# A change to a kernel

A Trainium2 kernel in raw Bass. Each change is traced through the code before it is run; then its result is given, and at the end why.

## The inputs

The reference program's inputs, by name, type and shape:

~~~text
x: float32 [16, 64, 512]
ctx_4096: float32 [16, 64, 512]
pos_BxS2: int32 [16, 64]
mask_BxSxS2_ik0: int32 [16, 64, 64]
mask_1x1xSxS2_ff0: float32 [1, 1, 64, 64]
g_xattn: float32 [2]
g_ffn: float32 [2]
L0_xattn_Wq: float32 [512, 4096]
L0_xattn_Wk: float32 [512, 1024]
L0_xattn_Wv: float32 [512, 1024]
L0_xattn_Wo: float32 [4096, 512]
L0_ffn_gate_w: float32 [16, 512]
L0_ffn_u: float32 [896, 512]
L0_ffn_g: float32 [896, 512]
L0_ffn_d: float32 [512, 896]
L1_xattn_Wq: float32 [4096, 512]
L1_xattn_Wk: float32 [1024, 512]
L1_xattn_Wv: float32 [1024, 512]
L1_xattn_Wo: float32 [512, 4096]
L1_xattn_q_norm_w: float32 [128]
L1_xattn_k_norm_w: float32 [128]
L1_ffn_A: float32 [4, 16, 512]
L1_ffn_B: float32 [4, 512, 16]
L1_ffn_Wr: float32 [4, 512]
~~~

## The kernel

This version passes the check below. Parts that the changes do not touch are left out, as marked.

~~~python
from contextlib import ExitStack
import concourse.bass as bass
import numpy as np
from concourse import mybir
P = 128
B, S, E = 16, 64, 512
T = B * S
NT = T // P
KC = E // P
H, G, D = 32, 8, 128
J = H // G
GB = 4
NB = G // GB
BW = GB * D
HALF = T // 2
PAIRS = NT // 2
JS = J * S
SC = PAIRS * JS
QB = 32
NQ = SC // QB
MAX_POS, THETA = 512, 10000.0
NX, INTER = 16, 56
FI = NX * INTER
# ... lines 24 to 29 stand in the diff
EPS = 1e-5
Q_SCALE = float(1.0 / np.sqrt(D))
MASKED = -1.0e30
BIG = 3.0e38
TAKEN, NO_MATCH = 3.3e38, 3.2e38
F32 = mybir.dt.float32
FR = mybir.dt.float32r
I32 = mybir.dt.int32
ALU = mybir.AluOpType
ACT = mybir.ActivationFunctionType
AX = mybir.AxisListType.X
def rope_constants():
    inv = np.float32(1.0) / np.float32(THETA) ** (np.arange(0, D, 2, dtype=np.float32) / np.float32(D))
# ... lines 43 to 49 stand in the diff
    class Stage:
        def __init__(self, name, again=None, earlier=None):
            self.name, self.made, self.earlier = name, again.made if again else {}, earlier or {}
        def __getitem__(self, what):
            if what not in self.made:
                self.made[what] = stack.enter_context(nc.semaphore(f"{self.name}_{what}"))
# ... lines 56 to 58 left out
    def alloc(where, *buffers):
        return [where.enter_context(nc.sbuf_tensor(n, shape, dt)) for n, shape, dt in buffers]
    with stack:
        ps_q = [stack.enter_context(nc.psum_tensor(f"ps_q{i}", [P, 512], F32)) for i in range(2)]
        ps_s = stack.enter_context(nc.psum_tensor("ps_s", [P, SC], F32))
        ps_b = [stack.enter_context(nc.psum_tensor(f"ps_b{i}", [P, 512], F32)) for i in range(4)]
        ps_h = [ps_s[:, 0:512], ps_s[:, 512:1024]]
# ... lines 66 to 68 left out
        hT_hi, hT_lo = alloc(stack, ("hT_hi", [P, KC, T], FR), ("hT_lo", [P, KC, T], FR))
        with ExitStack() as a:
            wo_last_b1, = alloc(a, ("wo_last_b1", [P, 2, E], FR))
        (cos_q, sin_q, ident, ones, gates_in, gates, eps_ln, eps_rms, zero_b, ln_buf, ln_stats_sb, ln_mv,
         ln_sd_sb, ln_rs_sb) = alloc(
            stack, ("cos_q", [P, T], F32), ("sin_q", [P, T], F32), ("ident", [P, P], F32), ("ones", [P, P], F32),
            ("gates_in", [P, 4], F32), ("gates", [P, 4], F32), ("eps_ln", [P, 1], F32), ("eps_rms", [P, 1], F32),
# ... lines 76 to 82 stand in the diff
        pair = lambda *parts: [f for f in zip(*parts)]
        with ExitStack() as a:
            kw_first = alloc(a, ("kw_raw0", [P, KC, BW], F32), ("kw_hi0", [P, KC, BW], FR), ("kw_lo0", [P, KC, BW], FR))
# ... lines 86 to 93 stand in the diff
            _, l_lg, l_top, l_rep, l_ex, l_sum, l_rec, l_m, mT = alloc(
                a, ("pad_lora", [P, KC, J * D], F32), ("l_lg", [P, NT, 8], F32), ("l_top", [P, NT, 8], F32), ("l_rep", [P, NT, 8], F32),
                ("l_ex", [P, NT, LX], F32), ("l_sum", [P, NT], F32), ("l_rec", [P, NT], F32),
                ("l_m", [P, NT, LX, LR], F32), ("mT", [P, NT // 2, P], F32))
        alloc(stack, ("region_first", [P, 3 * KC * BW], F32))
        with ExitStack() as here:
# ... lines 100 to 106 left out
            with ExitStack() as a:
                c_raw, = alloc(a, ("c_raw", [P, KC, T], F32))
            kT_st, = alloc(here, ("kT_st", [P, GB, T], F32))
            with ExitStack() as a:
                rope_rows, = alloc(a, ("rope_rows", [P, NT, 2 * D], F32))
# ... lines 112 to 123 stand in the diff
                a, ("a_raw", [P, KC, P], F32), ("b_raw", [P, LO], F32), ("a_mean", [P, P], F32), ("gate_l", [P, 1], F32))
        alloc(stack, ("region_second", [P, 4 * KC * P + 4 * FH + FI], F32))
        with ExitStack() as a:
            u_raw, = alloc(a, ("u_raw", [P, KC, FI], F32))
        with ExitStack() as here:
# ... lines 129 to 133 left out
            with ExitStack() as a:
                wo_last_b0, = alloc(a, ("wo_last_b0", [P, 2, E], FR))
            r_t, r_s, r_q, r_pad, s_sb, p_sb = alloc(
                here, ("r_t", [P, SC // 2], F32), ("r_s", [P, NQ], F32),
                ("r_q", [P, NQ], F32), ("r_pad", [P, SC // 2 - 2 * NQ], F32), ("s_sb", [P, SC], F32), ("p_sb", [P, SC], F32))
# ... lines 139 to 160 stand in the diff
        att_signals = {"wq_in": 16 * G, "wo_in": 16 * G, "k_in0": 16 * G, "k_in1": 16 * G, "v_in": 32 * G, "mask_in": 16,
                       "wq_hi": J * G, "wq_lo": J * G, "wo_hi": J * G, "wo_lo": J * G}
        for per_unit, names in ((1, "scored s_turned s_masked mx_part s_max s_shifted p_exp sm_part sm_all p_rec "
                                    "p_normed p_turned p_hi p_lo"),
# ... lines 165 to 168 left out
        att = [Stage("att")]
        att.append(Stage("att", att[0], att_signals))
        lns = [Stage("ln")]
        for n in range(1, 4):
            lns.append(Stage("ln", lns[0], {k: n * v for k, v in ln_signals.items()}))
        moe, lora = Stage("moe"), Stage("lora")
# ... lines 175 to 178 left out
        def wide(t, inner):
            return t.unsqueeze(2).to_broadcast([t.shape[0], t.shape[1], inner])
        def three(dst, l_hi, l_lo, r_hi, r_lo, first, last):
            nc.tensor.matmul(dst, l_hi, r_hi, start=first, stop=False)
            nc.tensor.matmul(dst, l_hi, r_lo, start=False, stop=False)
            return nc.tensor.matmul(dst, l_lo, r_hi, start=False, stop=last)
# ... lines 185 to 193 left out
        def ln_sd(act, c, h, parts=HALVES):
            act.wait_ge(*c("moments", parts[h][1]))
            own = slice(*parts[h])
            nc.scalar.activation(ln_sd_sb[:, own], ln_mv[:, own, 1], ACT.Sqrt, bias=eps_ln[:, 0:1]).then_inc(c["sd"], 1)
        def ln_rs(dve, c, h, parts=HALVES):
            dve.wait_ge(*c("sd", h + 1))
            own = slice(*parts[h])
            nc.vector.reciprocal(ln_rs_sb[:, own], ln_sd_sb[:, own]).then_inc(c["rs"], 1)
        def ln_rs_act(act, c, h, parts=HALVES):
            act.wait_ge(*c("moments", parts[h][1]))
            own = slice(*parts[h])
            nc.scalar.activation(ln_sd_sb[:, own], ln_mv[:, own, 1], ACT.Ln, bias=eps_ln[:, 0:1]).then_inc(c["sd"], 1)
            act.wait_ge(*c("sd", h + 1))
            nc.scalar.activation(ln_rs_sb[:, own], ln_sd_sb[:, own], ACT.Exp, bias=zero_b[:, 0:1], scale=-0.5).then_inc(c["rs"], 1)
        def ln_norm(dve, c, i):
# ... lines 209 to 212 left out
            nc.vector.tensor_scalar(ln_buf[:, i % 2, :], x_sb[:, i, :], ln_mv[:, i, 0:1], ln_rs_sb[:, i:i + 1],
                                    ALU.subtract, ALU.mult).then_inc(c["normed"], 1)
        def ln_turn(pe, c, i):
            pe.wait_ge(*c("normed", i + 1))
            if i >= 2:
                pe.wait_ge(*c("lo", i - 1))
            for k in range(KC):
                last = nc.tensor.transpose(ps_h[i % 2][:, k * P:(k + 1) * P], ln_buf[:, i % 2, k * P:(k + 1) * P], ident[:, :])
            last.then_inc(c["transposed"], 1)
        def ln_high(act, c, i):
            act.wait_ge(*c("transposed", i + 1))
            nc.scalar.activation(hT_hi[:, :, i * P:(i + 1) * P], ps_h[i % 2].rearrange("p (k t) -> p k t", k=KC),
                                 ACT.Copy).then_inc(c["hi"], 1)
        def ln_low(dve, c, i):
            dve.wait_ge(*c("hi", i + 1))
            nc.vector.tensor_tensor(hT_lo[:, :, i * P:(i + 1) * P], ps_h[i % 2].rearrange("p (k t) -> p k t", k=KC),
                                    hT_hi[:, :, i * P:(i + 1) * P].bitcast(F32), ALU.subtract).then_inc(c["lo"], 1)
# ... lines 230 to 270 left out
        def prep_dve(dve):
# ... lines 272 to 282 left out
            for m in range(2 * KC):
# ... lines 284 to 289 left out
                own = slice(half * HALF, (half + 1) * HALF)
                nc.vector.tensor_tensor(cT_lo[:, k, own], c_raw[:, k, own], cT_hi[:, k, own].bitcast(F32), ALU.subtract).then_inc(c["ctx_lo"], 1)
        def prep_act(act):
# ... lines 293 to 296 left out
            for m in range(2 * KC):
# ... lines 298 to 302 left out
                own = slice(half * HALF, (half + 1) * HALF)
# ... lines 304 to 327 left out
        def kv_sync_spill(sp, n):
            c = kv
            kind, lay, cb = BLOCKS[n]
            own = slice(cb * GB, (cb + 1) * GB)
# ... lines 332 to 335 left out
            elif kind == "k":
                for half in range(2):
                    tok = slice(half * HALF, (half + 1) * HALF)
# ... lines 339 to 405 left out
        def kv_pe(pe):
# ... lines 407 to 421 left out
                        last = nc.tensor.matmul(kv_banks[i][:, :], (cT_hi if ctx_part == "hi" else cT_lo)[:, k, i * P:(i + 1) * P],
                                                (kw_hi if w_part == "hi" else kw_lo)[0][:, k, :], start=k == 0 and (ctx_part, w_part) == parts[0],
                                                stop=k == KC - 1 and (ctx_part, w_part) == parts[2])
# ... lines 425 to 427 left out
            for n in range(LATE):
# ... lines 429 to 431 left out
                for i in range(NT) if n else range(4, NT):
# ... lines 433 to 436 left out
                    bank = kv_banks[i % 4]
                    if (kind, lay) == ("k", 0):
                        g, half = divmod(i, 2)
                        own, col = slice(half * HALF, (half + 1) * HALF), slice(g * D, (g + 1) * D)
# ... lines 441 to 542 left out
        def kv_dve(dve):
            c = kv
            half_d = D // 2
            def rotate_key(cb, n, i):
                half = i % 2
                tok = slice(half * HALF, (half + 1) * HALF)
                bank = kv_banks[i % 4]
# ... lines 550 to 719 left out
        def wo_parts(lay, g, j):
            if not (isinstance(g, int) and g == G - 1):
                return wo_hi[:, j, :], wo_lo[:, j, :]
            hi = wo_last_a[:, j, :] if j < 2 else (wo_last_b0, wo_last_b1)[lay][:, j - 2, :]
# ... lines 724 to 731 left out
        def att_pe(pe, lay, beside):
# ... lines 733 to 810 left out
            def step(g, h, do_project, do_score, do_finish, next_wq):
                us, up = 2 * g + h - 1, 2 * g + h - 2
# ... lines 813 to 910 left out
        def att_act(act, lay, beside):
# ... lines 912 to 917 left out
            def queries(u, h, j):
# ... lines 919 to 921 left out
                bank = query_bank(lay, h, j)
# ... lines 923 to 956 left out
            def step(g, h, do_project, do_score, do_finish, next_wq):
                uq, us, up = 2 * g + h, 2 * g + h - 1, 2 * g + h - 2
# ... lines 959 to 1048 left out
        def att_pool(pool, lay):
            c = att[lay]
            def wo_low(g, j):
                pool.wait_ge(*c("wo_hi", 4 * g + j + 1))
                hi, lo = wo_parts(lay, g, j)
# ... lines 1054 to 1135 left out
        def att_dve(dve, lay, beside):
            c = att[lay]
            def rotate(u, h, j):
# ... lines 1139 to 1144 left out
                tok = slice(h * HALF, (h + 1) * HALF)
# ... lines 1146 to 1175 left out
            def with_other(dst, src, op):
                for k in range(4):
                    own, other = slice(k * QB, (k + 1) * QB), slice((k ^ 1) * QB, ((k ^ 1) + 1) * QB)
# ... lines 1179 to 1203 left out
            def add_output(u, h, t):
                n = 4 * u + t
                dve.wait_ge(*c("y_done", n + 1))
                if not (isinstance(u, int) and u == 0):
                    dve.wait_ge(*c("y_added", 4 * u if not (isinstance(u, int) and u == 2 * G - 2) else 4 * u - 4))
                i = h * PAIRS + t
                nc.vector.scalar_tensor_tensor(x_sb[:, i, :], out_bank(u, t)[:, :], gates[:, lay:lay + 1], x_sb[:, i, :],
                                               ALU.mult, ALU.add).then_inc(c["y_added"], 1)
            def step(g, h, do_project, do_score, do_finish, next_wq):
                uq, us, up = 2 * g + h, 2 * g + h - 1, 2 * g + h - 2
# ... lines 1214 to 1306 left out
                nc.vector.tensor_tensor(qk_w[:, :], qk_in[:, 0:1], qk_in[:, 1:2], ALU.mult).then_inc(c["qk_w"], 1)
# ... lines 1308 to 1380 left out
            ln_norm(dve, ln, 2)
            ln_norm(dve, ln, 3)
            ln_low(dve, ln, 0)
            ln_low(dve, ln, 1)
# ... lines 1385 to 1425 stand in the diff
            if n == 0:
                act.wait_ge(moe[f"{w}_in"], 16)
            if m == 0:
                act.wait_ge(*att[0]("scored", 2 * G))
            if (w, n) == ("u", 0):
# ... lines 1431 to 1436 stand in the diff
            pool.wait_ge(moe["w_hi"], m + 1)
            raw, hi, lo = split_parts(m)
            nc.gpsimd.tensor_tensor(lo, raw, hi.bitcast(F32), ALU.subtract).then_inc(moe["w_lo"], 1)
        def moe_beside_pe(h, t):
            pass
        def moe_beside_act(h, t):
            for m in SPLITS[h, t]:
# ... lines 1444 to 1479 stand in the diff
            def hidden_parts(i, n):
                if isinstance(i, int) and i == NT - 1:
                    return last_hidden(hT_hi, n, n + 1)[:, 0, :], last_hidden(hT_lo, n, n + 1)[:, 0, :]
                return hdT_hi[:, n, :], hdT_lo[:, n, :]
            def hidden_t(i):
                pe.wait_ge(c["hid"], 2 * i + 2)
                if not (isinstance(i, int) and i == 0):
                    pe.wait_ge(c["hdT_lo"], 2 * i)
                for n in range(FT):
                    last = nc.tensor.transpose(ps_h[n // 4][:, (n % 4) * P:(n % 4 + 1) * P], hid[:, n * P:(n + 1) * P], ident[:, :])
                last.then_inc(c["hid_t"], 1)
            def down(i, r, between=None):
                pe.wait_ge(c["hdT_lo"], 2 * i + 2)
                if not (isinstance(i, int) and i < 2):
                    pe.wait_ge(c["x_added"], i - 1)
                for n in range(FT):
                    h_hi, h_lo = hidden_parts(i, n)
                    last = three(ps_b[2 + r][:, :], h_hi, h_lo, dT_hi[:, n, :], dT_lo[:, n, :], n == 0, n == FT - 1)
                    if between and n == FT // 2:
                        between()
                last.then_inc(c["down"], 1)
            def tile(i, r):
                up(i, r, 0)
# ... lines 1503 to 1532 stand in the diff
                pe.wait_ge(c["hdT_lo"], 2 * (NT - 1))
                ln_turn(pe, lns[2], 0)
                ln_turn(pe, lns[2], 1)
            def last_hidden_t():
                pe.wait_ge(*lns[2]("lo", PAIRS))
                hidden_t(NT - 1)
            up(NT - 1, 1, 1, first_turns)
            ln_turn(pe, lns[2], 2)
            ln_turn(pe, lns[2], 3)
            down(NT - 2, 0, last_hidden_t)
# ... lines 1543 to 1560 stand in the diff
                    own_home = isinstance(i, int) and i == NT - 1
                    if not (isinstance(i, int) and i in (0, NT - 1)):
                        act.wait_ge(c["down"], i)
# ... lines 1564 to 1602 stand in the diff
            for i in range(PAIRS):
                ln_high(act, lns[2], i)
            hidden_hi(NT - 1)
            for j in range(J):
                att_wq_high(act, 1, 0, j)
# ... lines 1608 to 1656 stand in the diff
                    hi, lo = hdT_hi[:, n0:n1, :], hdT_lo[:, n0:n1, :]
                    if isinstance(i, int) and i == NT - 1:
                        hi, lo = last_hidden(hT_hi, n0, n1), last_hidden(hT_lo, n0, n1)
                    nc.vector.tensor_tensor(lo, ps_h[b][:, 0:(n1 - n0) * P].rearrange("p (n t) -> p n t", t=P),
                                            hi.bitcast(F32), ALU.subtract).then_inc(c["hdT_lo"], 1)
            def add_output(i, r):
                dve.wait_ge(c["down"], i + 1)
# ... lines 1664 to 1669 stand in the diff
                add_output(i - 1, 1 - r)
# ... lines 1671 to 1676 stand in the diff
            ln_low(dve, lns[1], PAIRS + 1)
            ln_norm(dve, lns[1], PAIRS + 3)
# ... lines 1679 to 1724 stand in the diff
            ln_norm(dve, lns[2], 0)
            ln_norm(dve, lns[2], 1)
            ln_low(dve, lns[2], 0)
# ... lines 1728 to 1750 left out
        ROUTE_STEPS = 10 + 5
# ... lines 1752 to 1758 left out
        def lora_mean_pe(pe):
            pe.wait_ge(lora["a_in"], 16)
            pe.wait_ge(moe["gu"], 2 * NT)
# ... lines 1762 to 1764 left out
        def lora_mean_act(act):
            act.wait_ge(lora["a_sum"], 1)
            nc.scalar.activation(a_mean[:, :], ps_b[0][:, 0:P], ACT.Copy, scale=-1.0 / E).then_inc(lora["a_mean"], 1)
        def lora_center(pool):
            pool.wait_ge(lora["a_mean"], 1)
            nc.gpsimd.tensor_tensor(a_raw[:, :, :], a_raw[:, :, :], a_mean[:, :].unsqueeze(1).to_broadcast([P, KC, P]), ALU.add).then_inc(lora["a_c"], 1)
        def lora_turn(pe, i):
            pe.wait_ge(*x_added(i))
            if i < 2:
                pe.wait_ge(*att[1]("s_turned", 2 * G))
# ... lines 1775 to 1779 left out
        def lora_mid(pe, i):
# ... lines 1781 to 1783 left out
            bank = mid_banks[i // PAIRS]
# ... lines 1785 to 1794 left out
        def lora_x_act(act, i):
            act.wait_ge(lora["x_t"], i + 1)
            nc.scalar.activation(xT[:, :, i * P:(i + 1) * P], ps_h[i % 2].rearrange("p (k t) -> p k t", k=KC), ACT.Copy).then_inc(lora["x_T"], 1)
        def lora_beside_act(h, t):
            if (h, t) == (0, -1):
                nc.scalar.activation(gate_l[:, :], gates[:, 3:4], ACT.Copy, scale=LORA_SCALE).then_inc(lora["gate_l"], 1)
# ... lines 1801 to 1846 left out
        def lora_act(act):
            c = lora
            def exponentials(h):
                act.wait_ge(c["l_sh"], h + 1)
                own = slice(h * PAIRS, (h + 1) * PAIRS)
# ... lines 1852 to 1871 left out
        def lora_dve(dve):
            c = lora
            def route(h):
                own, tiles, done = slice(h * PAIRS, (h + 1) * PAIRS), range(h * PAIRS, (h + 1) * PAIRS), ROUTE_STEPS * h
                mid = mid_banks[h].rearrange("p (i m) -> p i m", m=P)
                dve.wait_ge(c["l_clear"], 2)
                dve.wait_ge(*lns[3]("rs", h + 1))
                dve.wait_ge(c["mid"], PAIRS * (h + 1))
                nc.vector.tensor_tensor(l_lg[:, own, 0:LX], mid[:, :, LM:LN], wide(ln_rs_sb[:, own], LX), ALU.mult).then_inc(c["route"], 1)
                dve.wait_ge(c["route"], done + 1)
                for i in tiles:
                    nc.vector.max(l_rep[:, i, :], l_lg[:, i, :]).then_inc(c["route"], 1)
                dve.wait_ge(c["route"], done + 5)
                nc.vector.tensor_tensor(l_ex[:, own, :], l_lg[:, own, 0:LX], wide(l_rep[:, own, 0], LX), ALU.subtract).then_inc(c["l_sh"], 1)
                nc.vector.tensor_copy(l_top[:, own, 0:2], l_rep[:, own, 0:2]).then_inc(c["route"], 1)
                dve.wait_ge(c["l_sh"], h + 1)
                dve.wait_ge(c["route"], done + 6)
                for i in tiles:
                    nc.vector.match_replace(l_rep[:, i, :], l_top[:, i, :], l_lg[:, i, :], TAKEN).then_inc(c["route"], 1)
                dve.wait_ge(c["route"], done + 10)
                dve.wait_ge(c["l_ex"], h + 1)
                nc.vector.scalar_tensor_tensor(l_ex[:, own, :], l_rep[:, own, 0:LX], TAKEN, l_ex[:, own, :], ALU.is_ge, ALU.mult).then_inc(c["route"], 1)
                dve.wait_ge(c["route"], done + 11)
                nc.vector.tensor_reduce(l_sum[:, own], l_ex[:, own, :], AX, ALU.add).then_inc(c["route"], 1)
                nc.vector.tensor_tensor(l_lg[:, own, 0:LX], l_ex[:, own, :], wide(ln_rs_sb[:, own], LX), ALU.mult).then_inc(c["route"], 1)
                dve.wait_ge(c["route"], done + 13)
                nc.vector.reciprocal(l_rec[:, own], l_sum[:, own]).then_inc(c["route"], 1)
                dve.wait_ge(c["route"], done + 14)
                nc.vector.tensor_tensor(l_ex[:, own, :], l_lg[:, own, 0:LX], wide(l_rec[:, own], LX), ALU.mult).then_inc(c["route"], 1)
                dve.wait_ge(c["route"], done + 15)
                nc.vector.tensor_tensor(l_m[:, own, :, :], mid[:, :, 0:LM].rearrange("p i (e r) -> p i e r", r=LR),
                                        l_ex[:, own, :].unsqueeze(3).to_broadcast([P, PAIRS, LX, LR]), ALU.mult).then_inc(c["gated"], 1)
            def add_output(i):
                dve.wait_ge(c["delta"], i + 1)
                nc.vector.tensor_tensor(x_sb[:, i, :], delta_bank(i)[:, :], x_sb[:, i, :], ALU.add).then_inc(c["x_added"], 1)
# ... lines 1907 to 1913 left out
        def _(sp):
# ... lines 1915 to 1921 left out
        def _(pool):
# ... lines 1923 to 1928 left out
        def _(act):
# ... lines 1930 to 1936 left out
        def _(pe):
# ... lines 1938 to 1943 left out
        def _(dve):
# ... lines 1945 to 1956 left out
def rows_in(w):
    return np.ascontiguousarray(w.reshape(-1, P, w.shape[1]).transpose(1, 0, 2))
def wide_to_p(w):
    return np.concatenate([w, np.zeros((w.shape[0], P - w.shape[1]), w.dtype)], axis=1)
def laid_out(i):
    mask0 = i["mask_BxSxS2_ik0"].reshape(2, PAIRS, 2, 2, QB, 2, QB).transpose(2, 5, 4, 0, 1, 3, 6).reshape(P, 2, PAIRS, 2, QB)
    mask1 = i["mask_1x1xSxS2_ff0"].reshape(2, QB, 2, QB).transpose(2, 1, 0, 3).reshape(S, 2, QB)
    ctx = i["ctx_4096"].reshape(T, E).T.reshape(KC, P, 2, HALF).transpose(2, 0, 1, 3)
    lora_ar = np.concatenate([i["L1_ffn_A"].reshape(LM, E), i["L1_ffn_Wr"]], axis=0).T
    return {
        "x": i["x"], "ctx_t": ctx, "pos": i["pos_BxS2"].reshape(NT, P).T, "mask0": mask0, "mask1": np.concatenate([mask1, mask1], axis=0),
        "gate_in": np.broadcast_to(np.concatenate([i["g_xattn"], i["g_ffn"]])[None, :], (P, 4)),
        "wq0": groups_in(i["L0_xattn_Wq"]), "wq1": groups_in(i["L1_xattn_Wq"].T),
# ... lines 1970 to 1976 stand in the diff
    import concourse.bacc as bacc
    from concourse.bass_utils import run_bass_kernel_spmd
    nc = bacc.Bacc("TRN2", target_bir_lowering=False, num_devices=1)
# ... lines 1980 to 1988 left out
~~~

## The check

Each version is built for the chip and then run in the instruction-level simulator with its race detector on. The run must end, and the outputs must be finite and agree with the reference within bounds. A version can fail by a data race, a semaphore race, a deadlock, NaN or inf, wrong values, a read of memory that it has not written, or a refusal by the build. The simulator fills memory that was never written with NaN and refuses most reads of bytes that still belong to an earlier tile.

## Change 1, to the kernel above

~~~diff
--- before.py
+++ after.py
@@ -24,6 +24,7 @@
 FT = FI // P
 FH = FI // 2
 XH = NX // 2
+RG = NX + FI
 LX, LR, LO = 4, 16, 512
 LM = LX * LR
 LORA_SCALE = 16.0 / float(np.sqrt(16.0))
@@ -43,7 +44,7 @@
     ang = np.arange(MAX_POS, dtype=np.float32)[:, None] * inv.astype(np.float32)[None, :]
     c, s = np.cos(ang).astype(np.float32), np.sin(ang).astype(np.float32)
     return np.concatenate([c, c, s, -s], axis=1)
-def build(nc, x, ctx_t, pos, mask0, mask1, gate_in, wq0, wq1, wk0, wk1, wv0, wv1, wo0, wo1, router_t, up_t, glu_t, down_t,
+def build(nc, x, ctx_t, pos, mask0, mask1, gate_in, wq0, wq1, wk0, wk1, wv0, wv1, wo0, wo1, up_t, rglu_t, down_t,
           qk_norm, lora_ar, lora_bt, rope_table, out):
     stack = ExitStack()
     stack = ExitStack()
@@ -76,7 +77,8 @@
             ("zero_b", [P, 1], F32), ("ln_buf", [P, 2, E], F32), ("ln_stats", [P, NT, 6], F32), ("ln_mv", [P, NT, 2], F32),
             ("ln_sd", [P, NT], F32), ("ln_rs", [P, NT], F32))
         mask_i, = alloc(stack, ("mask_i", [P, 2, PAIRS, 2, QB], I32))
-        alloc(stack, ("pad_small", [P, 136], F32))
+        mask1_sb, qk_in, qk_w, _ = alloc(stack, ("mask1_sb", [P, 2, QB], F32), ("qk_in", [P, 2], F32), ("qk_w", [P, 1], F32),
+                                         ("pad_small", [P, 136 - 2 * QB - 3], F32))
         kT_dram = nc.dram_tensor("kT_spill", [2, G, P, T], F32, kind="Internal").ap()
         v_hi_dram = nc.dram_tensor("v_hi_spill", [2, G, P, T], F32, kind="Internal").ap()
         v_lo_dram = nc.dram_tensor("v_lo_spill", [2, G, P, T], F32, kind="Internal").ap()
@@ -86,8 +88,7 @@
         with ExitStack() as a:
             wq_raw, wq_hi, wq_lo = alloc(a, ("wq_raw", [P, KC, J * D], F32), ("wq_hi", [P, KC, J * D], FR), ("wq_lo", [P, KC, J * D], FR))
         with ExitStack() as a:
-            d_raw, r_raw, rT_hi, rT_lo, gu1 = alloc(a, ("d_raw", [P, FT, E], F32), ("r_raw", [P, KC, P], F32), ("rT_hi", [P, KC, P], FR),
-                                                    ("rT_lo", [P, KC, P], FR), ("gu1", [P, 2, FH], F32))
+            d_raw, = alloc(a, ("d_raw", [P, FT, E], F32))
         with ExitStack() as a:
             wo_last_lo, = alloc(a, ("wo_last_lo", [P, J, E], FR))
         with ExitStack() as a:
@@ -112,12 +113,12 @@
             k_t1, k_t2, k_sq, k_ss = alloc(here, ("k_t1", [P, 2, BW], F32), ("k_t2", [P, 2, BW], F32), ("k_sq", [P, BW], F32),
                                            ("k_ss", [P, 3, GB], F32))
         with ExitStack() as a:
-            g_raw, = alloc(a, ("g_raw", [P, KC, FI], F32))
+            g_raw, = alloc(a, ("g_raw", [P, KC, RG], F32))
         with ExitStack() as a:
-            _, wo_last_a = alloc(a, ("pad_glu", [P, KC, FI], F32), ("wo_last_a", [P, 2, E], FR))
+            _, wo_last_a = alloc(a, ("pad_glu", [P, KC, RG], F32), ("wo_last_a", [P, 2, E], FR))
         with ExitStack() as a:
-            f_hi, f_lo, sg, gu, hid = alloc(
-                a, ("f_hi", [P, 2, KC, P], FR), ("f_lo", [P, 2, KC, P], FR), ("sg", [P, 2, FH], F32), ("gu", [P, 2, FH], F32),
+            _, sg, gu, hid = alloc(
+                a, ("pad_gated", [P, 4, KC, P], F32), ("sg", [P, 2, FH], F32), ("gu", [P, 2, FH], F32),
                 ("hid", [P, FI], F32))
         with ExitStack() as a:
             a_raw, b_raw, a_mean, gate_l = alloc(
@@ -139,22 +140,19 @@
             kT, qT = alloc(here, ("kT", [P, 2, HALF], F32), ("qT", [P, 2, J, HALF], F32))
             with ExitStack() as a:
                 q_t1, q_t2 = alloc(a, ("q_t1", [P, 2, HALF], F32), ("q_t2", [P, 2, HALF], F32))
-            q_sq, = alloc(here, ("q_sq", [P, J, HALF], F32))
-            mx_a, mx_b, mx_c, sm_a, sm_b, sm_c, p_rec, mask1_sb, qk_in, qk_w = alloc(
-                here, ("mx_a", [P, NQ], F32), ("mx_b", [P, NQ], F32), ("mx_c", [P, NQ], F32), ("sm_a", [P, NQ], F32),
-                ("sm_b", [P, NQ], F32), ("sm_c", [P, NQ], F32), ("p_rec", [P, NQ], F32), ("mask1_sb", [P, 2, QB], F32),
-                ("qk_in", [P, 2], F32), ("qk_w", [P, 1], F32))
+            q_sq, _ = alloc(here, ("q_sq", [P, J, HALF], F32), ("pad_router", [P, 2 * KC * NX], F32))
+            mx_a, mx_c, sm_a, sm_c, p_rec = alloc(
+                here, ("mx_a", [P, NQ], F32), ("mx_c", [P, NQ], F32), ("sm_a", [P, NQ], F32),
+                ("sm_c", [P, NQ], F32), ("p_rec", [P, NQ], F32))
         with ExitStack() as here:
-            dT_hi, dT_lo, x_lgT, uT_hi, uT_lo, hdT_hi, hdT_lo = alloc(
-                here, ("dT_hi", [P, FT, E], FR), ("dT_lo", [P, FT, E], FR), ("x_lgT", [NX, T], F32), ("uT_hi", [P, KC, FI], FR),
+            dT_hi, dT_lo, _, uT_hi, uT_lo, hdT_hi, hdT_lo = alloc(
+                here, ("dT_hi", [P, FT, E], FR), ("dT_lo", [P, FT, E], FR), ("pad_up", [P, T], F32), ("uT_hi", [P, KC, FI], FR),
                 ("uT_lo", [P, KC, FI], FR), ("hdT_hi", [P, FT, P], FR), ("hdT_lo", [P, FT, P], FR))
-            (x_lg, x_ex, x_p, x_top, x_rep, x_w) = alloc(
-                here, ("x_lg", [P, NT, NX], F32), ("x_ex", [P, NT, NX], F32), ("x_p", [P, NT, NX], F32), ("x_top", [P, NT, 8], F32),
-                ("x_rep", [P, NT, NX], F32), ("x_w", [P, NT, NX], F32))
-            alloc(here, ("pad_moe", [P, 576], F32))
-            (gT_hi, gT_lo, x_mx, x_sum, x_rec, x_two) = alloc(
-                here, ("gT_hi", [P, KC, FI], FR), ("gT_lo", [P, KC, FI], FR), ("x_mx", [P, NT], F32),
-                ("x_sum", [P, NT], F32), ("x_rec", [P, NT], F32), ("x_two", [P, NT], F32))
+            (x_lg, x_th, x_at, x_rep, x_w, x_top, x_two, x_mid, half_less) = alloc(
+                here, ("x_lg", [P, 2, NX], F32), ("x_th", [P, 2, NX], F32), ("x_at", [P, 2, NX], F32), ("x_rep", [P, 2, NX], F32),
+                ("x_w", [P, 2, NX], F32), ("x_top", [P, 2, 8], F32), ("x_two", [P, 2, 8], F32), ("x_mid", [P, 2], F32), ("half_less", [P, 1], F32))
+            alloc(here, ("pad_moe", [P, 576 + 704 - 10 * NX - 35], F32))
+            gT_hi, gT_lo = alloc(here, ("gT_hi", [P, KC, RG], FR), ("gT_lo", [P, KC, RG], FR))
         offset0 = mask_i.bitcast(F32)
         prep, kv = Stage("prep"), Stage("kv")
         units = 2 * G
@@ -1385,41 +1383,35 @@
             for t in (1, 2):
                 add_output(last, 1, t)
                 ln_stat(dve, ln, PAIRS + t, added)
+            add_output(last, 1, 3)
             ln_low(dve, ln, 2)
             ln_low(dve, ln, 3)
-            add_output(last, 1, 3)
             ln_stat(dve, ln, PAIRS + 3, added)
         def moe_load_g(sp):
-            sp.dma_start(g_raw[:, :, :], glu_t).then_inc(moe["g_in"], 16)
+            sp.dma_start(g_raw[:, :, :], rglu_t).then_inc(moe["g_in"], 16)
         def moe_sync(sp):
             c = moe
-            sp.wait_ge(*att[0]("q_done", J * 2 * G))
-            sp.dma_start(r_raw[:, :, :], router_t).then_inc(c["r_in"], 16)
             sp.wait_ge(*att[0]("y_done", 4 * (2 * G - 2)))
             sp.dma_start(u_raw[:, :, :], up_t).then_inc(c["u_in"], 16)
-            sp.wait_ge(c["w_hi"], 1 + 2 * FT)
-            sp.wait_ge(c["w_lo"], 1 + 2 * FT)
             sp.wait_ge(*att[0]("y_done", 4 * 2 * G))
             sp.dma_start(d_raw[:, :, :], down_t).then_inc(c["d_in"], 16)
             sp.wait_ge(c["w_hi"], len(splits))
             sp.wait_ge(c["w_lo"], len(splits))
-            sp.wait_ge(c["logits"], 2)
-            sp.wait_ge(c["hid"], 4)
             att_load_wq(sp, 1, 0)
         def last_hidden(hT, n0, n1):
             return hT[:, n0 // 4, HALF + n0 % 4 * P:HALF + (n0 % 4 + n1 - n0) * P].rearrange("p (n t) -> p n t", t=P)
-        splits = ([("r", 0)] + [(w, n) for w in "gu" for n in range(4)] + [(w, n) for w in "gu" for n in range(4, FT)]
+        splits = ([(w, n) for w in "gu" for n in range(4)] + [(w, n) for w in "gu" for n in range(4, FT)]
                   + [("d", n) for n in range(FT)])
-        GU_SPLITS = {("g", 0): 5, ("u", 0): 9, ("g", 1): 12, ("u", 1): 15}
-        SPLITS = {(0, -1): (0, 1, 2, 3, 4), (1, -1): (5, 6, 7, 8), (1, 0): (9, 10), (1, 1): (11, 12), (1, 2): (13,), (1, 3): (14,)}
+        GU_SPLITS = {("g", 0): 4, ("u", 0): 8, ("g", 1): 11, ("u", 1): 14}
+        SPLITS = {(0, -1): (0, 1, 2, 3), (1, -1): (4, 5, 6, 7), (1, 0): (8, 9), (1, 1): (10, 11), (1, 2): (12,), (1, 3): (13,)}
         def split_parts(m):
             w, n = splits[m]
-            raw, hi, lo = {"r": (r_raw, rT_hi, rT_lo), "g": (g_raw, gT_hi, gT_lo), "u": (u_raw, uT_hi, uT_lo), "d": (d_raw, dT_hi, dT_lo)}[w]
-            if w == "r":
-                return raw[:, :, :], hi[:, :, :], lo[:, :, :]
+            raw, hi, lo = {"g": (g_raw, gT_hi, gT_lo), "u": (u_raw, uT_hi, uT_lo), "d": (d_raw, dT_hi, dT_lo)}[w]
             if w == "d":
                 return raw[:, n, :], hi[:, n, :], lo[:, n, :]
             own = slice(n * P, (n + 1) * P)
+            if w == "g":
+                own = slice(NX + n * P if n else 0, NX + (n + 1) * P)
             return raw[:, :, own], hi[:, :, own], lo[:, :, own]
         def split_high(act, m):
             w, n = splits[m]
@@ -1431,6 +1423,7 @@
                 act.wait_ge(*att[0]("o_done", 4 * 2 * G))
             if (w, n) == ("d", 0):
                 act.wait_ge(*att[0]("y_done", 4 * 2 * G))
+                act.wait_ge(moe["w_lo"], 2 * FT)
             raw, hi, lo = split_parts(m)
             nc.scalar.activation(hi, raw, ACT.Copy).then_inc(moe["w_hi"], 1)
         def split_low(pool, m):
@@ -1444,36 +1437,24 @@
                 split_high(nc.scalar, m)
         def moe_beside_dve(h, t):
             pass
-        def gated_values(i):
-            return gu1 if isinstance(i, int) and i == 1 else gu
         def moe_pe(pe):
             c = moe
-            def logits(h):
-                pe.wait_ge(*lns[1]("lo", (h + 1) * PAIRS))
-                for k in range(KC):
-                    last = three(ps_b[2][:, :], rT_hi[:, k, :], rT_lo[:, k, :], hT_hi[:, k, h * HALF:(h + 1) * HALF],
-                                 hT_lo[:, k, h * HALF:(h + 1) * HALF], k == 0, k == KC - 1)
-                last.then_inc(c["logits"], 1)
-            def logits_t():
-                pe.wait_ge(c["lgT"], 2)
-                for i in range(NT):
-                    last = nc.tensor.transpose(ps_h[0][:, i * NX:(i + 1) * NX], x_lgT[:, i * P:(i + 1) * P], ident[0:NX, 0:NX])
-                last.then_inc(c["lg_t"], 1)
             def up(i, r, half, between=None):
-                direct = isinstance(i, int) and i < 3
-                if half == 0 and not direct:
-                    pe.wait_ge(c["f_hi"], i - 2)
-                    pe.wait_ge(c["f_lo"], i - 2)
-                if not (isinstance(i, int) and i == 0):
+                if i > 0:
                     pe.wait_ge(c["gu"], 2 * i + half - 1)
+                if half == 0:
+                    pe.wait_ge(*lns[1]("lo", i + 1))
                 for bank, hi, lo, name in ((ps_q[half], gT_hi, gT_lo, "g_done"), (ps_b[half], uT_hi, uT_lo, "u_done")):
-                    if isinstance(i, int) and i == 0:
+                    if i == 0:
                         pe.wait_ge(c["w_lo"], GU_SPLITS[name[0], half])
+                        if name == "u_done":
+                            pe.wait_ge(*att[0]("y_added", (2 * G - 1) * PAIRS + half + 1))
+                    elif name == "g_done" and half == 0:
+                        pe.wait_ge(c["x_lg"], i)
+                    cols = slice(half * FH, (half + 1) * FH) if name == "u_done" else slice(half * (NX + FH), NX + (half + 1) * FH)
                     for k in range(KC):
-                        t_hi = hT_hi[:, k, i * P:(i + 1) * P] if direct else f_hi[:, r, k, :]
-                        t_lo = hT_lo[:, k, i * P:(i + 1) * P] if direct else f_lo[:, r, k, :]
-                        last = three(bank[:, 0:FH], t_hi, t_lo, hi[:, k, half * FH:(half + 1) * FH],
-                                     lo[:, k, half * FH:(half + 1) * FH], k == 0, k == KC - 1)
+                        tok = slice(i * P, (i + 1) * P)
+                        last = three(bank[:, 0:cols.stop - cols.start], hT_hi[:, k, tok], hT_lo[:, k, tok], hi[:, k, cols], lo[:, k, cols], k == 0, k == KC - 1)
                     last.then_inc(c[name], 1)
                     if between and name == "g_done":
                         between()
@@ -1503,30 +1484,22 @@
                 hidden_t(i - 1)
                 up(i, r, 1)
                 down(i - 1, 1 - r)
-            pe.wait_ge(*att[0]("y_added", 2 * G * PAIRS - 1))
-            pe.wait_ge(c["w_lo"], 1)
-            logits(0)
+            def turns(i):
+                ln_turn(pe, lns[1], i)
+                ln_turn(pe, lns[1], i + 1)
+            pe.wait_ge(*att[0]("y_added", (2 * G - 1) * PAIRS))
+            up(0, 0, 0)
+            turns(PAIRS)
+            up(0, 0, 1)
+            turns(PAIRS + 2)
+            up(1, 1, 0)
+            hidden_t(0)
+            up(1, 1, 1)
             pe.wait_ge(*att[0]("y_added", 2 * G * PAIRS))
-            up(0, 0, 0)
-            ln_turn(pe, lns[1], PAIRS)
-            ln_turn(pe, lns[1], PAIRS + 1)
-            up(0, 0, 1)
-            ln_turn(pe, lns[1], PAIRS + 2)
-            ln_turn(pe, lns[1], PAIRS + 3)
-            up(1, 1, 0)
-            logits(1)
-            up(1, 1, 1, logits_t)
-            up(2, 0, 0)
-            hidden_t(0)
-            def finish():
-                pe.wait_ge(c["w_lo"], len(splits))
-                down(0, 0)
-                hidden_t(1)
-            up(2, 0, 1, finish)
-            down(1, 1)
-            with pe.Fori(1, NT // 2 - 1) as m:
-                tile(2 * m + 1, 1)
-                tile(2 * m + 2, 0)
+            pe.wait_ge(c["w_lo"], len(splits))
+            down(0, 0)
+            for i in range(2, NT - 1):
+                tile(i, i % 2)
             up(NT - 1, 1, 0)
             hidden_t(NT - 2)
             def first_turns():
@@ -1543,18 +1516,20 @@
             down(NT - 1, 1)
         def moe_act(act):
             c = moe
-            def logits(h):
-                act.wait_ge(c["logits"], h + 1)
-                nc.scalar.activation(x_lgT[:, h * HALF:(h + 1) * HALF], ps_b[2][0:NX, :], ACT.Copy).then_inc(c["lgT"], 1)
+            def logits(i, r):
+                act.wait_ge(c["g_done"], 2 * i + 1)
+                if i >= 2:
+                    act.wait_ge(c["x_rep"], i - 1)
+                nc.scalar.activation(x_lg[:, r, :], ps_q[0][:, 0:NX], ACT.Copy).then_inc(c["x_lg"], 1)
+            def tanh(i, r):
+                act.wait_ge(c["x_mid"], i + 1)
+                nc.scalar.activation(x_th[:, r, :], x_lg[:, r, :], ACT.Tanh, bias=x_mid[:, r:r + 1]).then_inc(c["x_th"], 1)
             def silu(i, half):
                 act.wait_ge(c["g_done"], 2 * i + half + 1)
                 if not (isinstance(i, int) and i == 0):
                     act.wait_ge(c["gu"], 2 * i + half - 1)
-                nc.scalar.activation(sg[:, half, :], ps_q[half][:, 0:FH], ACT.Silu, bias=zero_b[:, 0:1]).then_inc(c["silu"], 1)
-            def tokens(i, r):
-                if not (isinstance(i, int) and i == 3):
-                    act.wait_ge(c["u_done"], 2 * i - 2)
-                nc.scalar.activation(f_hi[:, r, :, :], hT_hi[:, :, bass.ts(i, P)].bitcast(F32), ACT.Copy).then_inc(c["f_hi"], 1)
+                own = slice(NX, NX + FH) if half == 0 else slice(0, FH)
+                nc.scalar.activation(sg[:, half, :], ps_q[half][:, own], ACT.Silu, bias=zero_b[:, 0:1]).then_inc(c["silu"], 1)
             def hidden_hi(i):
                 for b, (n0, n1) in enumerate(((0, 4), (4, FT))):
                     act.wait_ge(c["hid_t"], i + 1)
@@ -1564,39 +1539,30 @@
                     nc.scalar.activation(last_hidden(hT_hi, n0, n1) if own_home else hdT_hi[:, n0:n1, :], ps_h[b][:, 0:(n1 - n0) * P].rearrange("p (n t) -> p n t", t=P),
                                          ACT.Copy).then_inc(c["hdT_hi"], 1)
             def tile(i, r):
-                tokens(i + 1, 1 - r)
+                logits(i, r)
                 silu(i, 0)
+                tanh(i, r)
                 hidden_hi(i - 1)
                 silu(i, 1)
             ln_sd(act, lns[1], 1)
-            logits(0)
+            logits(0, 0)
             act.wait_ge(c["w_lo"], GU_SPLITS["g", 1])
             silu(0, 0)
+            tanh(0, 0)
             ln_high(act, lns[1], PAIRS)
             ln_high(act, lns[1], PAIRS + 1)
             silu(0, 1)
+            for m in (14, 15):
+                split_high(act, m)
             ln_high(act, lns[1], PAIRS + 2)
             ln_high(act, lns[1], PAIRS + 3)
-            for m in (15, 16):
+            for m in range(16, len(splits)):
                 split_high(act, m)
-            silu(1, 0)
-            for m in (17, 18, 19):
-                split_high(act, m)
-            logits(1)
-            silu(1, 1)
-            act.wait_ge(c["x_lg"], 1)
-            nc.scalar.activation(x_ex[:, :, :], x_lg[:, :, :], ACT.Exp, bias=zero_b[:, 0:1]).then_inc(c["x_ex"], 1)
-            for m in (20, 21):
-                split_high(act, m)
-            tokens(3, 1)
-            silu(2, 0)
-            hidden_hi(0)
-            silu(2, 1)
-            hidden_hi(1)
-            with act.Fori(1, NT // 2 - 1) as m:
-                tile(2 * m + 1, 1)
-                tile(2 * m + 2, 0)
+            for i in range(1, NT - 1):
+                tile(i, i % 2)
+            logits(NT - 1, 1)
             silu(NT - 1, 0)
+            tanh(NT - 1, 1)
             ln_sd(act, lns[2], 0)
             hidden_hi(NT - 2)
             silu(NT - 1, 1)
@@ -1608,49 +1574,53 @@
             ln_sd(act, lns[2], 1)
         def moe_pool(pool):
             c = moe
-            for m in range(1 + 2 * FT):
+            for m in range(2 * FT):
                 split_low(pool, m)
-            pool.wait_ge(*att[0]("y_added", 2 * G * PAIRS))
-            nc.gpsimd.memset(x_top[:, :, :], -1.0).then_inc(c["top_clear"], 1)
-            def tokens(i, r):
-                if not (isinstance(i, int) and i == 3):
-                    pool.wait_ge(c["u_done"], 2 * i - 2)
-                nc.gpsimd.tensor_copy(f_lo[:, r, :, :], hT_lo[:, :, bass.ts(i, P)].bitcast(F32)).then_inc(c["f_lo"], 1)
-            def weigh(i, half):
+            def weigh(i, r, half):
+                if half == 0:
+                    pool.wait_ge(c["x_w"], i + 1)
                 pool.wait_ge(c["gu"], 2 * i + half + 1)
                 if not (isinstance(i, int) and i == 0):
                     pool.wait_ge(c["hid_t"], i)
-                w = x_w[:, bass.ds(i, 1), half * XH:(half + 1) * XH].rearrange("p o e -> p (o e)")
+                w = x_w[:, r, half * XH:(half + 1) * XH]
                 nc.gpsimd.tensor_tensor(hid[:, half * FH:(half + 1) * FH].rearrange("p (e n) -> p e n", e=XH),
-                                        gated_values(i)[:, half, :].rearrange("p (e n) -> p e n", e=XH), wide(w, INTER), ALU.mult).then_inc(c["hid"], 1)
-            def tile(i, r, after):
-                if after:
-                    tokens(i + 1, 1 - r)
-                weigh(i, 0)
-                weigh(i, 1)
-            pool.wait_ge(*lns[1]("lo", PAIRS))
+                                        gu[:, half, :].rearrange("p (e n) -> p e n", e=XH), wide(w, INTER), ALU.mult).then_inc(c["hid"], 1)
+            def tile(i, r):
+                weigh(i, r, 0)
+                weigh(i, r, 1)
             pool.wait_ge(c["w_lo"], GU_SPLITS["g", 1])
-            for n in range(FT):
-                split_low(pool, 1 + 2 * FT + n)
-            pool.wait_ge(c["x_w"], 1)
-            tile(0, 0, False)
-            tile(1, 1, False)
-            tile(2, 0, True)
-            with pool.Fori(1, NT // 2 - 1) as m:
-                tile(2 * m + 1, 1, True)
-                tile(2 * m + 2, 0, True)
-            tile(NT - 1, 1, False)
+            for n in range(4):
+                split_low(pool, 2 * FT + n)
+            tile(0, 0)
+            for n in range(4, FT):
+                split_low(pool, 2 * FT + n)
+            for i in range(1, NT):
+                tile(i, i % 2)
             for j in range(J):
                 att_wq_low(pool, 1, 0, j)
         def moe_dve(dve):
             c = moe
+            def route(i, r):
+                dve.wait_ge(c["x_lg"], i + 1)
+                nc.vector.max(x_top[:, r, :], x_lg[:, r, :]).then_inc(c["x_top"], 1)
+                if i >= 2:
+                    dve.wait_ge(c["hid"], 2 * i - 2)
+                dve.wait_ge(c["x_top"], i + 1)
+                nc.vector.scalar_tensor_tensor(x_mid[:, r:r + 1], x_top[:, r, 0:1], x_top[:, r, 1:2], half_less[:, 0:1], ALU.add, ALU.mult).then_inc(c["x_mid"], 1)
+                nc.vector.tensor_copy(x_two[:, r, 0:2], x_top[:, r, 0:2]).then_inc(c["x_two"], 1)
+                dve.wait_ge(c["x_two"], i + 1)
+                nc.vector.match_replace(x_rep[:, r, :], x_two[:, r, :], x_lg[:, r, :], TAKEN).then_inc(c["x_rep"], 1)
+                dve.wait_ge(c["x_rep"], i + 1)
+                nc.vector.tensor_scalar(x_at[:, r, :], x_rep[:, r, :], TAKEN, 0.5, ALU.is_ge, ALU.mult).then_inc(c["x_at"], 1)
+                dve.wait_ge(c["x_at"], i + 1)
+                dve.wait_ge(c["x_th"], i + 1)
+                nc.vector.scalar_tensor_tensor(x_w[:, r, :], x_th[:, r, :], 1.0, x_at[:, r, :], ALU.add, ALU.mult).then_inc(c["x_w"], 1)
             def gated(i, half):
                 dve.wait_ge(c["silu"], 2 * i + half + 1)
                 dve.wait_ge(c["u_done"], 2 * i + half + 1)
-                if not (isinstance(i, int) and i < 2):
-                    before = 0 if isinstance(i, int) and i == 2 else i - 1
-                    dve.wait_ge(c["hid"], 2 * before + half + 1)
-                nc.vector.tensor_tensor(gated_values(i)[:, half, :], ps_b[half][:, 0:FH], sg[:, half, :], ALU.mult).then_inc(c["gu"], 1)
+                if not (isinstance(i, int) and i == 0):
+                    dve.wait_ge(c["hid"], 2 * i + half - 1)
+                nc.vector.tensor_tensor(gu[:, half, :], ps_b[half][:, 0:FH], sg[:, half, :], ALU.mult).then_inc(c["gu"], 1)
             def hidden_lo(i):
                 for b, (n0, n1) in enumerate(((0, 4), (4, FT))):
                     dve.wait_ge(c["hdT_hi"], 2 * i + b + 1)
@@ -1664,6 +1634,7 @@
                 xi = x_sb[:, bass.ds(i, 1), :].rearrange("p o e -> p (o e)")
                 nc.vector.scalar_tensor_tensor(xi, ps_b[2 + r][:, :], gates[:, 2:3], xi, ALU.mult, ALU.add).then_inc(c["x_added"], 1)
             def tile(i, r):
+                route(i, r)
                 gated(i, 0)
                 hidden_lo(i - 1)
                 gated(i, 1)
@@ -1671,6 +1642,10 @@
             ln_rs(dve, lns[1], 1)
             ln_norm(dve, lns[1], PAIRS)
             ln_norm(dve, lns[1], PAIRS + 1)
+            nc.vector.memset(x_two[:, :, :], NO_MATCH).then_inc(c["x_clear"], 1)
+            nc.vector.memset(half_less[:, :], -0.5).then_inc(c["x_clear"], 1)
+            dve.wait_ge(c["x_clear"], 2)
+            route(0, 0)
             gated(0, 0)
             ln_low(dve, lns[1], PAIRS)
             ln_norm(dve, lns[1], PAIRS + 2)
@@ -1679,46 +1654,10 @@
             gated(0, 1)
             ln_low(dve, lns[1], PAIRS + 2)
             ln_low(dve, lns[1], PAIRS + 3)
-            gated(1, 0)
-            lg = ps_h[0][:, 0:NT * NX].rearrange("p (i e) -> p i e", e=NX)
-            dve.wait_ge(c["lg_t"], 1)
-            nc.vector.tensor_reduce(x_mx[:, :], lg, AX, ALU.max).then_inc(c["route"], 1)
-            dve.wait_ge(c["route"], 1)
-            nc.vector.tensor_tensor(x_lg[:, :, :], lg, wide(x_mx[:, :], NX), ALU.subtract).then_inc(c["x_lg"], 1)
-            dve.wait_ge(c["x_ex"], 1)
-            nc.vector.tensor_reduce(x_sum[:, :], x_ex[:, :, :], AX, ALU.add).then_inc(c["route"], 1)
-            dve.wait_ge(c["route"], 2)
-            nc.vector.reciprocal(x_rec[:, :], x_sum[:, :]).then_inc(c["route"], 1)
-            dve.wait_ge(c["route"], 3)
-            nc.vector.tensor_tensor(x_p[:, :, :], x_ex[:, :, :], wide(x_rec[:, :], NX), ALU.mult).then_inc(c["route"], 1)
-            dve.wait_ge(c["route"], 4)
-            for i in range(NT):
-                nc.vector.max(x_rep[:, i, 0:8], x_p[:, i, :]).then_inc(c["route"], 1)
-            dve.wait_ge(c["route"], 4 + NT)
-            dve.wait_ge(c["top_clear"], 1)
-            nc.vector.tensor_copy(x_top[:, :, 0:2], x_rep[:, :, 0:2]).then_inc(c["route"], 1)
-            nc.vector.tensor_tensor(x_two[:, :], x_rep[:, :, 0], x_rep[:, :, 1], ALU.add).then_inc(c["route"], 1)
-            dve.wait_ge(c["route"], 6 + NT)
-            nc.vector.reciprocal(x_rec[:, :], x_two[:, :]).then_inc(c["route"], 1)
-            for i in range(NT):
-                nc.vector.match_replace(x_rep[:, i, :], x_top[:, i, :], x_p[:, i, :], -1.0).then_inc(c["route"], 1)
-            dve.wait_ge(c["route"], 7 + 2 * NT)
-            nc.vector.tensor_scalar(x_rep[:, :, :], x_rep[:, :, :], 0.0, None, ALU.max).then_inc(c["route"], 1)
-            dve.wait_ge(c["route"], 8 + 2 * NT)
-            nc.vector.tensor_tensor(x_p[:, :, :], x_p[:, :, :], x_rep[:, :, :], ALU.subtract).then_inc(c["route"], 1)
-            dve.wait_ge(c["route"], 9 + 2 * NT)
-            nc.vector.tensor_tensor(x_w[:, :, :], x_p[:, :, :], wide(x_rec[:, :], NX), ALU.mult).then_inc(c["x_w"], 1)
-            gated(1, 1)
-            gated(2, 0)
-            hidden_lo(0)
-            add_output(0, 0)
-            hidden_lo(1)
-            gated(2, 1)
-            add_output(1, 1)
-            with dve.Fori(1, NT // 2 - 1) as m:
-                tile(2 * m + 1, 1)
-                tile(2 * m + 2, 0)
+            for i in range(1, NT - 1):
+                tile(i, i % 2)
             ln_stats(dve, lns[2], 0, lambda i: (c["x_added"], i + 1))
+            route(NT - 1, 1)
             gated(NT - 1, 0)
             hidden_lo(NT - 2)
             ln_rs(dve, lns[2], 0)
@@ -1970,7 +1909,8 @@
         "wk0": key_value_blocks(i["L0_xattn_Wk"]), "wk1": key_value_blocks(i["L1_xattn_Wk"].T),
         "wv0": key_value_blocks(i["L0_xattn_Wv"]), "wv1": key_value_blocks(i["L1_xattn_Wv"].T),
         "wo0": groups_out(i["L0_xattn_Wo"]), "wo1": groups_out(i["L1_xattn_Wo"].T),
-        "router_t": rows_in(wide_to_p(i["L0_ffn_gate_w"].T)), "up_t": rows_in(i["L0_ffn_u"].T), "glu_t": rows_in(i["L0_ffn_g"].T),
+        "up_t": rows_in(i["L0_ffn_u"].T),
+        "rglu_t": rows_in(np.concatenate([i["L0_ffn_gate_w"], i["L0_ffn_g"]], axis=0).T),
         "down_t": rows_in(i["L0_ffn_d"].T), "qk_norm": np.stack([i["L1_xattn_q_norm_w"], i["L1_xattn_k_norm_w"]], axis=1),
         "lora_ar": rows_in(wide_to_p(lora_ar)), "lora_bt": i["L1_ffn_B"].transpose(0, 2, 1).reshape(LM, LO), "rope_table": rope_constants()}
 def kernel(**inputs):
~~~

### Trace

1. The hunks, in order.
- RG = 16 + 896 = 912 is added; `router_t` goes, and `rglu_t` joins gate and glu weights.
- `mask1_sb`, `qk_in`, `qk_w` move into the old `pad_small` space (64 + 2 + 1 + 69 = 136 words).
- `r_raw`, `rT_hi`, `rT_lo`, `gu1` leave the region of `d_raw`.
- `g_raw` and `pad_glu` widen to RG; `f_hi`, `f_lo` become padding.
- `mx_b`, `sm_b` go and `pad_router` comes; the x_ buffers become two-slot; `gT_hi`, `gT_lo` widen.
- The tail of attention DVE moves `add_output(last, 1, 3)` ahead of `ln_low` 2 and 3.
- `moe_sync` drops waits; `splits` loses its first entry; the d split gains `w_lo`.
- PE, Act, Pool and DVE streams are rewritten: per-tile routing, no token copies, no `logits` matmuls, Python loops for `Fori`.
- The host inputs follow.

2. Space and overlays. The x_ tiles take 10*16 + 35 = 195 words and the pad 1085, 1280 in all, as before (704 + 576). Counted by sizes alone, from the base of that scope `gT_hi` therefore would still start at word 18432 and `gT_lo` would end at 25728. On the attention side kT, qT and q_sq make 1024 + 4096 + 2048 = 7168 words; if they start at 18432, as the old sizes suggest, the new 128 words of `pad_router` absorb the growth. By these sizes `mx_a` then begins where `gT_lo` ends. `wo_last_a` occupies words 3648 to 4672 of a 4736-word region. Nothing overflows. Uses of `mx_b` and `sm_b` would be in lines left out, so nothing is concluded there.

3. Do the weight splits cover their readers? Split g0 spans columns 0:144, g3 ends at 528, g6 ends at 912. `up` half 0 reads columns 0:464, covered at `w_lo` 4; half 1 reads 464:912, covered at 11; u needs 8 and 14. `GU_SPLITS` says 4, 8, 11, 14. `silu` reads 16:464 and then 0:448, and a matmul writes at most 464 columns of one bank. These agree.

4. `dT_hi` (3584 words) starts where `u_raw` (3584 words) starts. Could a d split overwrite u data still being split? The new `act.wait_ge(moe["w_lo"], 2 * FT)` holds the first one until all 14 lows are done. The removed waits on `logits` and `hid` in `moe_sync` protected rT and `gu1`, which no longer exist.

5. Routing. For tile 0, `x_mid` = -(t0 + t1)/2, the tanh sees half the difference, and `x_w` = (tanh + 1) * 0.5 on the two taken entries: a softmax over two. `x_two` columns 2 to 7 come from the memset NO_MATCH, waited by `x_clear` 2. Slot reuse at i = 2: `logits` waits `x_rep` 1, and `route` waits `hid` 2 before it reaches `x_w`. At i = 7 these are 6 and 12. The values are right and the slots are guarded. `scalar_tensor_tensor` and `match_replace` work on SBUF operands in slices that start at one partition.

6. PSUM `ps_q` and `ps_b`. `up(1, 1, 0)` waits `gu` 1 and `x_lg` 1, so both readers of `ps_q[0]` and the reader of `ps_b[0]` are done. At i = 0 the u parts wait `y_added` 61 and 62, and PE waits 64 before `down(0, 0)` writes `ps_b[2]`. The assignment of `out_bank` is left out, but these numbers suit one bank per t.

7. Progress. DVE `route(0, 0)` needs `x_lg` 1 from Act, which needs `g_done` 1; PE gives that after lo 1 and w_lo 4. `tanh` needs `x_mid`, which precedes the `x_th` wait. `turns(4)` needs normed 5 and 6, both issued before `route`. Pool finishes lows 14 to 17, then `tile(0)`. `gated(1, 0)` waits `hid` 1. No cycle shows in trips 1, 2 or the tail.

8. The `ps_h` banks. `ln_turn(6)` writes `ps_h[0]` and `ln_turn(7)` writes `ps_h[1]`. Each has two readers: Act `ln_high` and DVE `ln_low`, which reads `ps_h[i % 2]` as its first input. The next PE writer of both banks is `hidden_t(0)`, placed after `turns(PAIRS + 2)` and `up(1, 1, 0)`. What orders it after the reads for tiles 6 and 7?

Its own wait is `pe.wait_ge(c["hid"], 2 * i + 2)`, so `hid` 2; the `hdT_lo` wait is skipped for i = 0. On PE since the turns there are `gu` 1, `lo` 2 from `wait_ge(*lns[1]("lo", i + 1))`, and `x_lg` 1. `ln_turn(7)` itself waited only lo 6, meaning tiles 0 to 5.

9. Follow `hid` 2 back. Pool `weigh(0, 0, 1)` waits `gu` 2, and Pool earlier waited `x_w` 1 and `w_hi` 18 through `split_low` of m = 17. Act issues splits 14 and 15, then `ln_high` 6 and 7, then 16 and later, so `w_hi` 18 does cover the Act reads: the PSUM page of the Trainium skill calls the ScalarE queue strict FIFO.

The DVE reads are different. DVE order is `gated(0, 1)`, `ln_low` 6, `ln_low` 7, `tile(1)`. `gu` 2 is raised by `gated(0, 1)`, ahead of both lows. No Act split 16 or 17 waits on lo, and nothing else in Pool's `tile(0)` does. Thus `hid` can reach 2 while `ln_low` 6 or 7 is unissued or running, and `hidden_t(0)` may overwrite `ps_h[0]` and `ps_h[1]` under it.

The removed code had `logits(1)` before `hidden_t(0)`, with `wait_ge(*lns[1]("lo", (h + 1) * PAIRS))`, which is lo 8. That was an ordering wait for these banks; its replacement in `up` asks for 2 at this place.

10. Could another path close it? `up` first requires lo 7 at tile 6 and lo 8 at tile 7, much later. `hidden_t(1)` follows `hdT_lo` 2, which DVE raises after both lows, but `hidden_t(0)` precedes it. The Pool lows and `weigh` make the DVE reads likely to finish first in time, yet no wait says so. The PSUM page also says TensorE and VectorE on one bank and quadrant at once raise a collision, so this is a real hazard.

11. The rest, briefly. `down(i)` reuses its bank after `x_added` i - 1, `hidden_hi` waits `down` i, and `att_load_wq` follows all 21 splits. `hid` overlays `wo_last_a`, but `gu` depends on PE matmuls issued after the last y matmul. These hold.

12. Weighing. The one fault found is the unordered pair of DVE `ln_low(6)`/`ln_low(7)` reads and PE `hidden_t(0)` writes of `ps_h`. Values would probably come out right on the simulated timing, so the race detector is where this should stop. A detector that only noticed overlap in time could let it by, which is the remaining doubt.

Verdict before the run: it fails with a data race (chance of passing: 12 in 100).

### Result

The version failed with a data race.

~~~text
PsumBankConflict: PSUM bank conflict (core 0): PE WRITE(ps_s) and the earlier DVE READ(ps_s) both use PSUM bank 2, partitions 0-31, and nothing orders them: the earlier instruction is DVE instruction #772 and engine PE is only synchronized with DVE instructions through #771.
Prior Instruction I-7717 : DVE TensorTensor wait:S[ln_hi]>=15 out=[dt.float32r@hT_lo_set+768:[[4096, 128], [1024, 4], [1, 128]]] in=[dt.float32@ps_s_set:[[1024, 128], [1, 512]], dt.float32@hT_hi_set+768:[[4096, 128], [1024, 4], [1, 128]]] op=AluOpType.subtract  update:S[ln_lo]++1
Current Instruction I-4629 :  PE Matmult wait:S[moe_hid]>=2 out=[dt.float32@ps_s_set:[[1024, 128], [1, 128]]] in=[dt.float32@ident_set:[[128, 128], [1, 128]], dt.float32@hid_set:[[896, 128], [1, 128]]] start_tensor_calc=True stop_tensor_calc=True is_transpose=True tile_size=(128, 128) tile_position=(0, 0) 
~~~

## Trying a fix

Step 9 found this. I-7717, DVE #772 behind `ln_hi` 15, is `ln_low` of tile 6; I-4629 is `hidden_t(0)` behind `moe_hid` 2. `hid` 2 covers DVE only through #771. PE must wait for all NT lows first; the next low reads the other bank.

~~~diff
--- before.py
+++ after.py
@@ -1494,4 +1494,5 @@
             turns(PAIRS + 2)
             up(1, 1, 0)
+            pe.wait_ge(*lns[1]("lo", NT))
             hidden_t(0)
             up(1, 1, 1)
~~~

Waiting for lo 8 orders both DVE reads before the transposes into `ps_h[0]` and `ps_h[1]`. No cycle appears: `ln_low` 6 and 7 need only Act's highs of turns already issued and work on tile 0. Later `hidden_t` calls wait `hdT_lo`, which follows these lows. The remaining risk is a fault in later tiles or in left-out lines that the early stop hid, for example the overlays of the second attention layer. Chance of passing: 84 in 100.

The patched version passed the check.

The run confirms that with PE waiting lo 8 before `hidden_t(0)` the check passes; the patched version was not run on a chip. The patch cures the fault and takes back no other part of the change. Its single wait for lo 8 also holds the transposes into `ps_h[0]` until `ln_low` 7 is done, although that low reads only `ps_h[1]`. The forecast's "need only Act's highs of turns already issued and work on tile 0" is false: `ln_high` 6 stands behind `split_high` 14 and 15, and split 14 waits `d_in`, `y_done` and `w_lo` 14. No cycle follows.

## Why change 1 failed

The deciding rule is that two engines on one PSUM bank and quadrant need an ordering wait. It is in the message and on the PSUM page of the Trainium skill, which says that the hardware does not arbitrate and raises an error, so the hazard is real on a chip. Before the change, `logits(1)` supplied one such wait: it stood before `hidden_t(0)` and waited lo 8.

The trace in hindsight. The forecast before the run was right. Steps 8 and 9 decided it, and they hold. Recounted: 10 * 16 + 35 = 195 words with a pad of 1085, 18432 and 25728 words by sizes alone, `GU_SPLITS` 4, 8, 11, 14, and 21 splits. The message names only tile 6; tile 7's half of the finding rests on the code, since its low follows on the same queue and reads the other bank. The doubt in step 12, that a detector watching only overlap in time might let it by, is settled: the checker objected because "nothing orders them". Step 2 left the uses of `mx_b` and `sm_b` open and step 6 inferred `out_bank`, because those lines are left out. The patched version passed with both as they were. Step 12's remark that values would probably come out right was not tested.

To carry over. When a change removes a computation that carried a wait, list the later PSUM writes on that engine that relied on it, especially those whose own wait is skipped for the first tile, and check every reader of those banks.
